# Group-interleaved row layout for the per-edge stores, static gathers in the relation-maximum phase, and a later add with wider window loads in the attention phase

A Trainium2 kernel in raw Bass, reviewed for correctness before it was run.

## The reference

~~~python
import numpy as np
import jax
import jax.numpy as jnp
def _softmax(x, axis=-1):
    return jax.nn.softmax(x, axis=axis)
def _gelu(x):
    return jax.nn.gelu(x, approximate=True)
def _silu(x):
    return jax.nn.silu(x)
def _sigmoid(x):
    return jax.nn.sigmoid(x)
def _layernorm(x, axis=-1, eps=1e-05):
    m = jnp.mean(x, axis=axis, keepdims=True)
    v = jnp.var(x, axis=axis, keepdims=True)
    return (x - m) / jnp.sqrt(v + eps)
def _scatter_add(tgt, idx, src, axis=0):
    return tgt.at[idx].add(src)
def _segment_sum(src, seg, n):
    return jax.ops.segment_sum(src, seg, n)
kernel_name = 'mk_gnn_preln_d2_gnn_r8_e932bb'
def setup_inputs(seed: int=0):
    np.random.seed(seed)
    _w = jnp.asarray
    def _rec_inputs():
        import jax
        import jax.numpy as jnp
        _gk = jax.random.key(seed)
        x = -0.000202 + 1 * jax.random.normal(jax.random.fold_in(_gk, 1), (6250, 128), jnp.float32)
        _s = jax.random.randint(jax.random.fold_in(_gk, 2), (50000,), 0, 6250, jnp.int32)
        _d = jax.random.randint(jax.random.fold_in(_gk, 3), (50000,), 0, 6250, jnp.int32)
        _loop = jnp.arange(6250, dtype=jnp.int32)
        src = jnp.concatenate([_s, _d, _loop])
        dst = jnp.concatenate([_d, _s, _loop])
        _o = jnp.argsort(dst, stable=True)
        src = src[_o]
        dst = dst[_o]
        edge_attr_64 = -8.62073e-06 + 0.999901 * jax.random.normal(jax.random.fold_in(_gk, 12), (106250, 64), jnp.float32)
        edge_type_4 = jax.random.randint(jax.random.fold_in(_gk, 14), (106250,), 0, 4, jnp.int32)
        return (x, src, dst, edge_attr_64, edge_type_4)
    x, src, dst, edge_attr_64, edge_type_4 = _rec_inputs()
    def _L0_gnn_setup():
        import jax, jax.numpy as jnp
        import numpy as np
        N = 6250
        E = 100000
        IN = 128
        OUT = 128
        R = 4
        H = 8
        D = OUT // H
        NEG_SLOPE = 0.2
        def _hgnn_forward(node_inp, edge_index, edge_type, W_rel, att_src_rel, att_dst_rel, bias_rel, W_self, W_cross, att_src_lang, att_dst_lang, bias_lang):
            src, dst = (edge_index[0], edge_index[1])
            def rel_gat(W, a_s, a_d, b, mask):
                x = (node_inp @ W).reshape(N, H, D)
                es = jnp.einsum('nhd,hd->nh', x, a_s)
                ed = jnp.einsum('nhd,hd->nh', x, a_d)
                logit = jax.nn.leaky_relu(es[src] + ed[dst], NEG_SLOPE)
                logit = jnp.where(mask[:, None], logit, -1e+30)
                mx = jax.ops.segment_max(logit, dst, num_segments=N)
                mx = jnp.maximum(mx, -1e+30)
                p = jnp.exp(logit - mx[dst]) * mask[:, None]
                den = jax.ops.segment_sum(p, dst, num_segments=N)
                alpha = p / jnp.where(den > 0, den, 1.0)[dst]
                msg = alpha[..., None] * x[src]
                out = jax.ops.segment_sum(msg, dst, num_segments=N)
                tmask = jax.ops.segment_sum(mask.astype(jnp.float32), dst, num_segments=N) > 0
                return (out.reshape(N, OUT) + b, tmask)
            rel_masks = edge_type[None, :] == jnp.arange(R)[:, None]
            rel_out, tmask = jax.vmap(rel_gat)(W_rel, att_src_rel, att_dst_rel, bias_rel, rel_masks)
            h = jax.nn.gelu(rel_out, approximate=False) @ W_cross
            S = node_inp @ W_self
            ent = jnp.concatenate([S[None], h], axis=0).reshape(R + 1, N, H, D)
            valid = jnp.concatenate([jnp.ones((1, N), bool), tmask], axis=0)
            ls = jnp.einsum('knhd,hd->knh', ent, att_src_lang)
            ld = jnp.einsum('nhd,hd->nh', ent[0], att_dst_lang)
            logit = jax.nn.leaky_relu(ls + ld[None], NEG_SLOPE)
            logit = jnp.where(valid[..., None], logit, -jnp.inf)
            alpha = jax.nn.softmax(logit, axis=0)
            out = jnp.einsum('knh,knhd->nhd', alpha, ent).reshape(N, OUT)
            return out + bias_lang
        key = jax.random.key(seed)
        ks = jax.random.split(key, 12)
        s = 0.05
        return {'node_inp': jax.random.normal(ks[0], (N, IN), dtype=jnp.float32), 'edge_index': jax.random.randint(ks[1], (2, E), 0, N), 'edge_type': jax.random.randint(ks[2], (E,), 0, R), 'W_rel': jax.random.normal(ks[3], (R, IN, OUT), dtype=jnp.float32) * s, 'att_src_rel': jax.random.normal(ks[4], (R, H, D), dtype=jnp.float32) * s, 'att_dst_rel': jax.random.normal(ks[5], (R, H, D), dtype=jnp.float32) * s, 'bias_rel': jax.random.normal(ks[6], (R, OUT), dtype=jnp.float32) * s, 'W_self': jax.random.normal(ks[7], (IN, OUT), dtype=jnp.float32) * s, 'W_cross': jax.random.normal(ks[8], (OUT, OUT), dtype=jnp.float32) * s, 'att_src_lang': jax.random.normal(ks[9], (H, D), dtype=jnp.float32) * s, 'att_dst_lang': jax.random.normal(ks[10], (H, D), dtype=jnp.float32) * s, 'bias_lang': jax.random.normal(ks[11], (OUT,), dtype=jnp.float32) * s}
    _L0_gnn_all = _L0_gnn_setup()
    _L0_gnn_in = {k: v for k, v in _L0_gnn_all.items() if k in ('W_rel', 'att_src_rel', 'att_dst_rel', 'bias_rel', 'W_self', 'W_cross', 'att_src_lang', 'att_dst_lang', 'bias_lang')}
    del _L0_gnn_all
    def _L1_gnn_setup():
        import jax, jax.numpy as jnp
        import numpy as np
        NEG_SLOPE = 0.01
        N_NODES = 12500
        N_EDGES = 62500
        IN_DIM, OUT_DIM, EF_DIM, EMB_DIM = (128, 128, 64, 256)
        def leaky_relu(x):
            return jnp.where(x >= 0, x, NEG_SLOPE * x)
        key = jax.random.key(seed)
        ks = jax.random.split(key, 8)
        s = 0.05
        nf = jax.random.normal(ks[0], (N_NODES, IN_DIM), dtype=jnp.float32)
        ef = jax.random.normal(ks[1], (N_EDGES, EF_DIM), dtype=jnp.float32)
        src = jax.random.randint(ks[2], (N_EDGES,), 0, N_NODES, dtype=jnp.int32)
        dst = jax.random.randint(ks[3], (N_EDGES,), 0, N_NODES, dtype=jnp.int32)
        We1 = jax.random.normal(ks[4], (2 * IN_DIM + EF_DIM, EMB_DIM), dtype=jnp.float32) * s
        We2 = jax.random.normal(ks[5], (EMB_DIM, OUT_DIM), dtype=jnp.float32) * s
        Wn1 = jax.random.normal(ks[6], (IN_DIM + OUT_DIM, EMB_DIM), dtype=jnp.float32) * s
        Wn2 = jax.random.normal(ks[7], (EMB_DIM, OUT_DIM), dtype=jnp.float32) * s
        return {'nf': nf, 'ef': ef, 'src': src, 'dst': dst, 'We1': We1, 'We2': We2, 'Wn1': Wn1, 'Wn2': Wn2}
    _L1_gnn_all = _L1_gnn_setup()
    _L1_gnn_in = {k: v for k, v in _L1_gnn_all.items() if k in ('We1', 'We2', 'Wn1', 'Wn2')}
    del _L1_gnn_all
    return {'x': x, 'src': src, 'dst': dst, 'edge_attr_64': edge_attr_64, 'edge_type_4': edge_type_4, 'L0_gnn_W_rel': _L0_gnn_in['W_rel'], 'L0_gnn_att_src_rel': _L0_gnn_in['att_src_rel'], 'L0_gnn_att_dst_rel': _L0_gnn_in['att_dst_rel'], 'L0_gnn_bias_rel': _L0_gnn_in['bias_rel'], 'L0_gnn_W_self': _L0_gnn_in['W_self'], 'L0_gnn_W_cross': _L0_gnn_in['W_cross'], 'L0_gnn_att_src_lang': _L0_gnn_in['att_src_lang'], 'L0_gnn_att_dst_lang': _L0_gnn_in['att_dst_lang'], 'L0_gnn_bias_lang': _L0_gnn_in['bias_lang'], 'L1_gnn_We1': _L1_gnn_in['We1'], 'L1_gnn_We2': _L1_gnn_in['We2'], 'L1_gnn_Wn1': _L1_gnn_in['Wn1'], 'L1_gnn_Wn2': _L1_gnn_in['Wn2']}
def reference(x, src, dst, edge_attr_64, edge_type_4, L0_gnn_W_rel, L0_gnn_att_src_rel, L0_gnn_att_dst_rel, L0_gnn_bias_rel, L0_gnn_W_self, L0_gnn_W_cross, L0_gnn_att_src_lang, L0_gnn_att_dst_lang, L0_gnn_bias_lang, L1_gnn_We1, L1_gnn_We2, L1_gnn_Wn1, L1_gnn_Wn2):
    import jax
    import jax.numpy as jnp
    def _L0_gnn_ref(node_inp, edge_index, edge_type, W_rel, att_src_rel, att_dst_rel, bias_rel, W_self, W_cross, att_src_lang, att_dst_lang, bias_lang):
        import jax, jax.numpy as jnp
        import numpy as np
        N = 6250
        E = 100000
        IN = 128
        OUT = 128
        R = 4
        H = 8
        D = OUT // H
        NEG_SLOPE = 0.2
        def _hgnn_forward(node_inp, edge_index, edge_type, W_rel, att_src_rel, att_dst_rel, bias_rel, W_self, W_cross, att_src_lang, att_dst_lang, bias_lang):
            src, dst = (edge_index[0], edge_index[1])
            def rel_gat(W, a_s, a_d, b, mask):
                x = (node_inp @ W).reshape(N, H, D)
                es = jnp.einsum('nhd,hd->nh', x, a_s)
                ed = jnp.einsum('nhd,hd->nh', x, a_d)
                logit = jax.nn.leaky_relu(es[src] + ed[dst], NEG_SLOPE)
                logit = jnp.where(mask[:, None], logit, -1e+30)
                mx = jax.ops.segment_max(logit, dst, num_segments=N)
                mx = jnp.maximum(mx, -1e+30)
                p = jnp.exp(logit - mx[dst]) * mask[:, None]
                den = jax.ops.segment_sum(p, dst, num_segments=N)
                alpha = p / jnp.where(den > 0, den, 1.0)[dst]
                msg = alpha[..., None] * x[src]
                out = jax.ops.segment_sum(msg, dst, num_segments=N)
                tmask = jax.ops.segment_sum(mask.astype(jnp.float32), dst, num_segments=N) > 0
                return (out.reshape(N, OUT) + b, tmask)
            rel_masks = edge_type[None, :] == jnp.arange(R)[:, None]
            rel_out, tmask = jax.vmap(rel_gat)(W_rel, att_src_rel, att_dst_rel, bias_rel, rel_masks)
            h = jax.nn.gelu(rel_out, approximate=False) @ W_cross
            S = node_inp @ W_self
            ent = jnp.concatenate([S[None], h], axis=0).reshape(R + 1, N, H, D)
            valid = jnp.concatenate([jnp.ones((1, N), bool), tmask], axis=0)
            ls = jnp.einsum('knhd,hd->knh', ent, att_src_lang)
            ld = jnp.einsum('nhd,hd->nh', ent[0], att_dst_lang)
            logit = jax.nn.leaky_relu(ls + ld[None], NEG_SLOPE)
            logit = jnp.where(valid[..., None], logit, -jnp.inf)
            alpha = jax.nn.softmax(logit, axis=0)
            out = jnp.einsum('knh,knhd->nhd', alpha, ent).reshape(N, OUT)
            return out + bias_lang
        return _hgnn_forward(node_inp, edge_index, edge_type, W_rel, att_src_rel, att_dst_rel, bias_rel, W_self, W_cross, att_src_lang, att_dst_lang, bias_lang)
    def _L1_gnn_ref(nf, ef, src, dst, We1, We2, Wn1, Wn2):
        import jax, jax.numpy as jnp
        import numpy as np
        NEG_SLOPE = 0.01
        N_NODES = 12500
        N_EDGES = 62500
        IN_DIM, OUT_DIM, EF_DIM, EMB_DIM = (128, 128, 64, 256)
        def leaky_relu(x):
            return jnp.where(x >= 0, x, NEG_SLOPE * x)
        src_full = jnp.concatenate([src, dst])
        dst_full = jnp.concatenate([dst, src])
        ef_full = jnp.concatenate([ef, ef], axis=0)
        edge_in = jnp.concatenate([nf[src_full], nf[dst_full], ef_full], axis=-1)
        msg = leaky_relu(edge_in @ We1) @ We2
        red = jax.ops.segment_sum(msg, dst_full, num_segments=nf.shape[0])
        node_in = jnp.concatenate([nf, red], axis=-1)
        out_nf = leaky_relu(node_in @ Wn1) @ Wn2
        return out_nf
    edge_index = jnp.stack([src, dst])
    h = jnp.maximum(_layernorm(x, axis=-1), 0.0)
    x = x + _L0_gnn_ref(h, edge_index, edge_type_4, L0_gnn_W_rel, L0_gnn_att_src_rel, L0_gnn_att_dst_rel, L0_gnn_bias_rel, L0_gnn_W_self, L0_gnn_W_cross, L0_gnn_att_src_lang, L0_gnn_att_dst_lang, L0_gnn_bias_lang)
    h = jnp.maximum(_layernorm(x, axis=-1), 0.0)
    x = x + _L1_gnn_ref(h, edge_attr_64, src, dst, L1_gnn_We1, L1_gnn_We2, L1_gnn_Wn1, L1_gnn_Wn2)
    return x
_drawn_inputs = setup_inputs
def setup_inputs(seed=0):
    import zlib
    import numpy as np
    out = dict(_drawn_inputs(seed))
    spreads = {}
    factors = {'L0_gnn_att_src_rel': 181.343,
     'L0_gnn_att_dst_rel': 200.0,
     'L0_gnn_bias_rel': 8.0,
     'L0_gnn_att_src_lang': 8.0,
     'L0_gnn_att_dst_lang': 101.879}
    for name, (base, spread) in spreads.items():
        noise = np.random.default_rng([zlib.crc32(name.encode()), seed]).standard_normal(out[name].shape)
        drawn = base * np.exp(spread * noise) if base else spread * noise
        out[name] = jnp.asarray(drawn.astype(out[name].dtype))
    for name, factor in factors.items():
        out[name] = (out[name] * factor).astype(out[name].dtype)
    return out
~~~

## The kernel before

This version passed the check below.

Parts that the change does not touch are left out, as marked.

~~~python
import concourse.bass as bass
from concourse import mybir
from contextlib import ExitStack
F32, I32, BF16 = mybir.dt.float32, mybir.dt.int32, mybir.dt.bfloat16
ALU = mybir.AluOpType
ACT = mybir.ActivationFunctionType
AX = mybir.AxisListType
ds = bass.ds
P = 128
N_NODES, N_EDGES = 6250, 106250
C = 128
R, H, D = 4, 8, 16
EF = 64
HID = 256
HW = D + 1
XR = H * HW
XW = XR + H
TILES = 50
NP = TILES * P
WIN = 64
WINDOWS = -(-N_NODES // WIN)
WSLOTS = NP // WIN
KWIN = 32
KWINDOWS = -(-N_NODES // KWIN)
KSLOTS = NP // KWIN
G = 8
U4 = 4
BLOCKS = -(-N_EDGES // P)
NB = -(-(BLOCKS + 1) // G) * G
SUM_ROWS = -(-(NP + P) // (4 * P)) * (4 * P)
STEPS = -(-(BLOCKS + WINDOWS - 1) // U4) * U4
KSTEPS = -(-(BLOCKS + KWINDOWS - 1) // U4) * U4
KC = -(-STEPS // P)
TERMS = 3
KKC = -(-KSTEPS // P)
KB = -(-NB // P)
RB, SB = 16, 8
STEP_TOP = (WINDOWS - 1) * 1024 + BLOCKS + 1
EPAD = BLOCKS * P + 2 * P
REC = 6
PAD_DST = 1 << 20
BIG = 1e30
SLOPE0, SLOPE1 = 0.2, 0.01
EPS = 1e-5
def flat(ap):
    return ap.rearrange("p a b -> p (a b)")
class Links:
# ... lines 48 to 57 left out
    def link(self, ins):
        self.mark(ins)
        self.wait()
def ticks(eng, groups, ring, depth, f):
    head = -(-(depth + ring) // ring) * ring
    full = groups - groups % ring
# ... lines 64 to 71 left out
def pipeline(eng, groups, ring, stages):
    def tick(t, h, has):
        for skew, f in stages:
            if has(skew):
                f(t - skew, (h - skew) % ring)
    ticks(eng, groups, ring, max(skew for skew, _ in stages), tick)
def past(j, n):
    return not isinstance(j, int) or j >= n
def filled(j, slot, ring, inc):
    return (j // ring + 1) * inc if isinstance(j, int) else (j - slot) * (inc // ring) + inc
class Chain:
# ... lines 83 to 90 left out
    def link(self, ins):
        self.mark(ins)
        self.eng.wait_ge(self.sem, self.j * self.per + self.n)
def settle(eng, K):
    eng.sem_inc(K.passed, 1)
def registers(nc, eng, engine, table, k, n, top, low=0):
    return nc.values_load_multi_w_load_instructions(table[0:1, ds(k, n)], engines=(engine,), min_val=low, max_val=top,
                                                    skip_runtime_bounds_check_because="the schedule bounds its values")[1]
class Windows:
    def __init__(self, nc, eng, engine, table, top, steps, ring, skew, low=0):
        self.get = lambda k, n: registers(nc, eng, engine, table, k, n, top, low)
        self.steps, self.ring, self.skew, self.held = steps, ring, skew, None
    def of(self, j, slot, lag=0, ahead=0):
        n, k = self.steps, j * self.steps - lag
        if isinstance(j, int):
# ... lines 106 to 111 left out
class Phase:
# ... lines 113 to 119 left out
    def sb(self, name, shape, dt=F32):
        return self.ctx.enter_context(self.nc.sbuf_tensor(f"{self.name}_{name}", shape, dt))
    def ps(self, name, shape):
# ... lines 123 to 125 left out
        t = self.ctx.enter_context(self.nc.psum_tensor(f"{self.name}_{name}", [shape[0], -(-n // 512) * 512], F32))
# ... lines 127 to 134 left out
    def sem(self, name):
        return self.ctx.enter_context(self.nc.semaphore(f"{self.name}_{name}"))
    def block(self):
        return self.ctx.enter_context(self.nc.Block())
def constants(nc, K):
    with Phase(nc, "const") as ph:
# ... lines 141 to 150 left out
        def _(pool):
            pool.iota(ramp_i[:, :], [[1, 256]], base=0, channel_multiplier=0).then_inc(s_iota, 1)
            pool.iota(part_i[:, :], [[0, 1]], base=0, channel_multiplier=1).then_inc(s_iota, 1)
            pool.iota(grid_i[:, :], [[1, KC]], base=0, channel_multiplier=KC).then_inc(s_iota, 1)
            pool.iota(kgrid_i[:, :], [[1, KKC]], base=0, channel_multiplier=KKC).then_inc(s_iota, 1)
            pool.iota(bgrid_i[:, :], [[1, KB]], base=0, channel_multiplier=KB).then_inc(s_iota, 1)
        @block.vector
        def _(dve):
            dve.wait_ge(s_iota, 5)
            L = K.setup.on(dve)
# ... lines 161 to 175 left out
class Plan:
    def __init__(self, ph, name, windows, kc):
        W = self.windows = windows
# ... lines 179 to 216 left out
def lists(nc, K, T):
    with Phase(nc, "list") as ph:
        NG = NB // G
        GE = G * P
        THR = 2 + TILES
# ... lines 222 to 246 left out
        inside = ph.sb("inside", [P, KKC, P])
        key = ph.sb("key", [P, KKC, P])
        key16 = ph.sb("key16", [P, KKC, P], BF16)
        inner = ph.sb("inner", [P, WINDOWS], I32)
        split = ph.sb("split", [P, WINDOWS])
        extra = ph.sb("extra", [P, KB, WINDOWS])
        more = ph.sb("more", [P, KB])
        ends = ph.sb("ends", [P, KB], I32)
        step_b = ph.sb("step_b", [P, KC])
        step_wb = ph.sb("step_wb", [P, KC], I32)
        plan, kplan = Plan(ph, "w", WINDOWS, KC), Plan(ph, "k", KWINDOWS, KKC)
        off_ps = ph.ps("off_ps", [P, 2 * P])
        tp_ps = [ph.ps(f"tp_ps{b}", [P, 4, P]) for b in range(4)]
        s_first, s_rec, s_made, s_get, s_row, s_st, s_off, s_tp, s_cp = (
            ph.sem(x) for x in ("first", "rec", "made", "get", "row", "st", "off", "tp", "cp"))
        AT_PAIRS, BEGIN, INDEX, AT_NODES, DIAG, STEPLIST, KEY, LOC = range(1, 9)
        block = ph.block()
        by_group = lambda t: t[:, :].rearrange("e (j u) -> e u j", u=G)
        by_step = lambda t, kc: t[:, :].rearrange("e (s k) -> e k s", k=kc)
# ... lines 266 to 280 left out
        def _(sp):
            sp.dma_start(first[:, :], T.first.to_broadcast([P, BLOCKS])).then_inc(s_first, 16)
            sp.dma_start(rec[:, :, :], T.rec[0:NB * P, :].rearrange("(j e) f -> j e f", e=GE)).then_inc(s_rec, 16)
            sp.wait_ge(s_row, 3)
            sp.dma_start(T.blk.rearrange("(j u) c -> j (u c)", u=G), rows[:, :, :, :].rearrange("j u f e -> j (u f e)")).then_inc(s_st, 16)
            sp.dma_start(T.srcs.rearrange("j (u e) -> j u e", u=G), rows[:, :, 0, :]).then_inc(s_st, 16)
            sp.wait_ge(s_made, BEGIN)
            sp.dma_start(T.begin, begin[:, :]).then_inc(s_st, 16)
            sp.wait_ge(s_st, 48)
            sp.wait_ge(s_made, STEPLIST)
            sp.dma_start(T.sched_w.rearrange("(p c) -> p c", c=KC), step_wb[:, :]).then_inc(s_st, 16)
            sp.dma_start(T.sched_e.rearrange("(p c) -> p c", c=KC), plan.e[:, :]).then_inc(s_st, 16)
            sp.dma_start(T.sched_l.rearrange("(p c) -> p c", c=KB), ends[:, :]).then_inc(s_st, 16)
            sp.dma_start(T.ksched_w.rearrange("(p c) -> p c", c=KKC), kplan.w[:, :]).then_inc(s_st, 16)
            sp.dma_start(T.ksched_e.rearrange("(p c) -> p c", c=KKC), kplan.e[:, :]).then_inc(s_st, 16)
            sp.wait_ge(s_st, 128)
            sp.wait_ge(s_made, LOC)
            sp.dma_start(T.key.rearrange("(p k) e -> p k e", k=KKC), key16[:, :, :]).then_inc(s_st, 16)
            sp.wait_ge(s_st, 144)
        @block.gpsimd
        def _(pool):
            pool.wait_ge(s_rec, 16)
            pool.tensor_copy(rows[:, :, 2, :], rec[:, :, 2].rearrange("j (u e) -> j u e", u=G)).then_inc(s_row, 1)
            for c in range(THR):
# ... lines 305 to 307 left out
                pool.indirect_dma_start(dst[:, c, :], None, T.dst,
                                        bass.IndirectOffsetOnAxis(ap=block_i[:, c:c + 1], axis=0)).then_inc(s_get, 16)
            pool.wait_ge(s_st, 48)
            pool.wait_ge(s_made, STEPLIST)
            settle(pool, K)
            for k in range(KKC):
                pool.indirect_dma_start(kstep[:, k, :, :].rearrange("p f e -> p (f e)"), None, T.blk,
                                        bass.IndirectOffsetOnAxis(ap=kplan.b[:, k:k + 1], axis=0)).then_inc(s_get, 16)
            for k in range(KC):
                pool.indirect_dma_start(step[:, k, :, :].rearrange("p f e -> p (f e)"), None, T.blk,
                                        bass.IndirectOffsetOnAxis(ap=plan.b[:, k:k + 1], axis=0)).then_inc(s_get, 16)
        @block.tensor
        def _(pe):
            pe.wait_ge(s_made, DIAG)
            pe.matmul(off_ps[:, :], K.ones[:, :], flat(diag[:, :, :]), start=True, stop=True).then_inc(s_off, 1)
            for g, (kind, ins, out, n) in enumerate(moves):
                if kind == 1:
# ... lines 325 to 327 left out
                elif kind == 4:
                    pe.wait_ge(s_get, 16 * (THR + KKC + KC))
                elif kind == 5:
                    pe.wait_ge(s_made, KEY)
# ... lines 332 to 339 left out
        def _(act):
            act.wait_ge(s_rec, 16)
            act.activation(rows[:, :, 0, :], rec[:, :, 0].rearrange("j (u e) -> j u e", u=G), ACT.Copy).then_inc(s_row, 1)
            for g, (kind, ins, out, n) in enumerate(moves):
                act.wait_ge(s_tp, g + 1)
                act.activation(out, tp_ps[g % 4][:, 0:len(ins), 0:n], ACT.Copy).then_inc(s_cp, 1)
        @block.vector
        def _(dve):
            L = K.setup.on(dve)
# ... lines 349 to 370 left out
            dve.tensor_scalar(begin[:, :], begin[:, :], -BIG, None, ALU.mult).then_inc(s_made, 1)
            dve.scalar_tensor_tensor(index[:, :], field(2), float(NP), field(0), ALU.mult, ALU.add).then_inc(s_made, 1)
            count(2, THR)
            dve.wait_ge(s_get, 16 * THR)
            position(0, 2)
            for c in range(2):
                L.mark(dve.tensor_scalar(diag[:, c, :], K.ident[:, :], edges[:, c:c + 1], None, ALU.mult))
            L.wait()
            dve.sem_inc(s_made, 1)
            dve.wait_ge(s_off, 1)
            L.link(dve.tensor_copy(off[:, :], off_ps[:, :]))
            L.link(dve.tensor_copy(off64[:, :], off[:, 0:2 * WINDOWS + 1:2]))
            kplan.pairs(dve, L, K, off[:, 0:KWINDOWS + 1], K.kgrid[:, :])
            plan.pairs(dve, L, K, off64[:, :], K.grid[:, :])
            L.link(dve.tensor_scalar(step_b[:, :], plan.bk[:, :], float(BLOCKS), 1.0, ALU.min, ALU.add))
            L.mark(dve.scalar_tensor_tensor(step_wb[:, :], plan.w[:, :], 1024.0, step_b[:, :], ALU.mult, ALU.add))
            L.link(dve.tensor_scalar(inner[:, :], off64[:, 0:WINDOWS], P - 1, None, ALU.bitwise_and))
            L.link(dve.scalar_tensor_tensor(split[:, :], inner[:, :], 0.0, plan.some[:, :], ALU.is_gt, ALU.mult))
            L.link(dve.tensor_tensor(extra[:, :, :], plan.first[:, :].unsqueeze(1).to_broadcast([P, KB, WINDOWS]),
                                     K.bgrid[:, :].unsqueeze(2).to_broadcast([P, KB, WINDOWS]), ALU.is_le))
            L.link(dve.tensor_tensor(extra[:, :, :], extra[:, :, :], split[:, :].unsqueeze(1).to_broadcast([P, KB, WINDOWS]), ALU.mult))
            L.link(dve.tensor_reduce(more[:, :], extra[:, :, :], AX.X, ALU.add))
            L.link(dve.scalar_tensor_tensor(ends[:, :], more[:, :], 1.0, K.bgrid[:, :], ALU.add, ALU.add))
            dve.sem_inc(s_made, 1)
            L.mark(dve.tensor_scalar(wbase[:, :], plan.w[:, :], float(WIN), None, ALU.mult))
            L.mark(dve.tensor_scalar(kbase[:, :], kplan.w[:, :], float(KWIN), None, ALU.mult))
            position(2, THR)
            L.mark(dve.tensor_scalar(K.last[:, :], edges[:, 2:THR], 1.0, 0.0, ALU.subtract, ALU.max))
            for c in range(TILES):
                L.link(dve.tensor_scalar(junk[:, 0:P], dst[:, 2 + c, :], thr0[:, c:c + 1], 0.0, ALU.is_equal, ALU.add,
                                         accum_out=K.has[:, c:c + 1]))
            L.link(dve.tensor_scalar(K.has[:, :], K.has[:, :], 1.0, None, ALU.min))
            dve.wait_ge(s_cp, 6)
            for r in range(R):
                L.mark(dve.tensor_scalar(K.outside[:, :, r], typT[:, :], float(r), -BIG, ALU.not_equal, ALU.mult))
            dve.wait_ge(s_get, 16 * (THR + KKC + KC))
            L.link(dve.tensor_tensor(kloc[:, :, :], kstep[:, :, 1, :], kbase[:, :].unsqueeze(2).to_broadcast([P, KKC, P]), ALU.subtract))
            L.mark(dve.tensor_scalar(inside[:, :, :], kloc[:, :, :], 0.0, None, ALU.is_ge))
# ... lines 409 to 413 left out
            dve.tensor_tensor(loc[:, :, :], step[:, :, 1, :], wbase[:, :].unsqueeze(2).to_broadcast([P, KC, P]),
                              ALU.subtract).then_inc(s_made, 1)
            dve.wait_ge(s_cp, len(moves))
            dve.wait_ge(s_made, LOC)
def node_inputs(nc, K, T):
    with Phase(nc, "node") as ph:
        NA = 2 * R + 2
        RH = R * H
        YS = 2 * RH
        YW = YS + C + 2 * H
# ... lines 424 to 464 left out
        def _(dve):
            L, M = Links(dve, s_v), K.setup.on(dve)
# ... lines 467 to 479 left out
            for q in range(2):
                half = slice(q * TILES // 2, (q + 1) * TILES // 2)
                dve.tensor_tensor(x[:, half, :], x[:, half, :],
                                  mean[:, half].unsqueeze(2).to_broadcast([P, TILES // 2, C]), ALU.subtract).then_inc(s_cent, 1)
            for q in range(2):
                half = slice(q * TILES // 2, (q + 1) * TILES // 2)
# ... lines 486 to 505 left out
        def _(act):
# ... lines 507 to 518 left out
            def evacuate(t, b):
# ... lines 520 to 522 left out
                act.activation(heads(rows[:, b, :, 0:XR])[:, :, :, 0:D],
                               x_ps[b][:, :, :].rearrange("p r (h d) -> p r h d", h=H), ACT.Copy).then_inc(s_rel, 1)
            pipeline(act, TILES, 2, [(0, normalize), (2, evacuate)])
        @block.tensor
# ... lines 527 to 544 left out
                    pe.wait_ge(s_small, t - 1)
                pe.matmul(flat(x_ps[b][:, :, :]), hT[:, b, :], flat(w_rel[:, :, :]), start=True, stop=True)
                pe.matmul(y_ps[b][:, :], hT[:, b, :], w_y[:, :], start=True, stop=True).then_inc(s_prod, 1)
            pipeline(pe, TILES, 2, [(0, transpose), (1, products)])
def relation_maxima(nc, K, T):
    with Phase(nc, "max") as ph:
        GROUPS = NB // G
        RG = 4
        RH = R * H
        idx = ph.sb("idx", [P, RG, G], I32)
        xe = ph.sb("xe", [P, RG, G, XW])
        begin = ph.sb("begin", [RH, 2, G * P])
        m = ph.sb("m", [P, 2, G, RH])
        run = ph.sb("run", [RH, 2, G * P])
        runT = ph.sb("runT", [P, RG, G, RH])
        srcf = ph.sb("srcf", [P, NB])
        real = ph.sb("real", [P, 1])
        src = ph.sb("src", [P, 2, G, P])
        junk = ph.sb("junk", [P, G, P], BF16)
        dup = ph.sb("dup", [P, G])
        rowf = ph.sb("rowf", [P, G])
        mT_ps = [ph.ps(f"mT_ps{b}", [RH, G * P]) for b in range(2)]
        runT_ps = [ph.ps(f"runT_ps{b}", [P, G, RH]) for b in range(2)]
        s_xe = [ph.sem(f"xe{b}") for b in range(RG)]
        s_xst = [ph.sem(f"xst{b}") for b in range(RG)]
        s_rst = [ph.sem(f"rst{b}") for b in range(RG)]
        s_beg = [ph.sem(f"beg{b}") for b in range(2)]
        s_src = [ph.sem(f"src{b}") for b in range(2)]
        s_idx, s_m, s_tr, s_scan, s_bk, s_rt, s_dup = (
            ph.sem(n) for n in ("idx", "m", "tr", "scan", "bk", "rt", "dup"))
        block = ph.block()
        xrows = T.xe.rearrange("(j u e) c -> j e u c", u=G, e=P)
        rrows = T.run.rearrange("(j u e) c -> j e u c", u=G, e=P)
        @block.sync
        def _(sp):
            def store_rows(j, b):
                sp.wait_ge(s_xe[b], filled(j, b, RG, 16 * G))
                settle(sp, K)
                sp.dma_start(xrows[ds(j, 1), :, :, :].rearrange("j e u c -> (j e) u c"), xe[:, b, :, :]).then_inc(s_xst[b], 16)
            def store_runs(j, b):
                sp.wait_ge(s_rt, j + 1)
                sp.dma_start(rrows[ds(j, 1), :, :, :].rearrange("j e u c -> (j e) u c"), runT[:, b, :, :]).then_inc(s_rst[b], 16)
            pipeline(sp, GROUPS, RG, [(1, store_rows), (3, store_runs)])
            for b in range(RG):
                sp.wait_ge(s_xst[b], 16 * (GROUPS // RG))
                sp.wait_ge(s_rst[b], 16 * (GROUPS // RG))
        @block.gpsimd
        def _(pool):
            def gather(j, b):
                pool.wait_ge(s_idx, j + 1)
                if past(j, RG):
                    pool.wait_ge(s_m, j - RG + 1)
                    pool.wait_ge(s_xst[b], filled(j, b, RG, 16) - 16)
                settle(pool, K)
                for u in range(G):
                    pool.indirect_dma_start(xe[:, b, u, :], None, T.rows,
                                            bass.IndirectOffsetOnAxis(ap=idx[:, b, u:u + 1], axis=0)).then_inc(s_xe[b], 16)
            pipeline(pool, GROUPS, RG, [(0, gather)])
        @block.vector
        def _(dve):
            L = K.setup.on(dve)
            end = slice(BLOCKS - 1, BLOCKS)
            L.mark(dve.tensor_copy(srcf[:, :], K.bsrc[:, :]))
            L.link(dve.tensor_scalar(real[:, :], K.part[:, :], float(N_EDGES - (BLOCKS - 1) * P), None, ALU.is_lt))
            L.link(dve.scalar_tensor_tensor(srcf[:, end], srcf[:, end], 1.0, real[:, :], ALU.add, ALU.mult))
            L.mark(dve.tensor_scalar(srcf[:, end], srcf[:, end], 1.0, None, ALU.subtract))
            L.link(dve.memset(srcf[:, BLOCKS:NB], -1.0))
            def separate(j, b):
                dve.wait_ge(s_xe[b], filled(j, b, RG, 16 * G))
                if past(j, 2):
                    dve.wait_ge(s_tr, j - 1)
                dve.tensor_tensor(m[:, b % 2, :, :].rearrange("p g (r h) -> p g r h", r=R),
                                  xe[:, b, :, XR:XW].unsqueeze(2).to_broadcast([P, G, R, H]),
                                  K.outside[:, ds(j * G, G), :].unsqueeze(3).to_broadcast([P, G, R, H]),
                                  ALU.add).then_inc(s_m, 1)
            def scan(j, b):
                dve.wait_ge(s_tr, j + 1)
                dve.wait_ge(s_beg[b % 2], filled(j, b, 2, 16) if isinstance(j, int) else (j - b % 2) * 8 + 16)
                if past(j, 1):
                    dve.wait_ge(s_scan, j)
                if past(j, 2):
                    dve.wait_ge(s_bk, j - 1)
                first = isinstance(j, int) and j == 0
                dve.tensor_tensor_scan(run[:, b % 2, :], begin[:, b % 2, :], mT_ps[b % 2][:, :],
                                       -BIG if first else run[:, 1 - b % 2, G * P - 1:G * P],
                                       ALU.add, ALU.max).then_inc(s_scan, 1)
            def firsts(j, b):
                dve.wait_ge(s_src[b % 2], filled(j, b, 2, 16) if isinstance(j, int) else (j - b % 2) * 8 + 16)
                for u in range(G):
                    last = dve.scalar_tensor_tensor(junk[:, u, :], src[:, b % 2, u, :], srcf[:, ds(j * G + u, 1)], K.upto[:, :],
                                                    ALU.is_equal, ALU.mult, accum_out=dup[:, u:u + 1])
                last.then_inc(s_dup, 1)
                dve.wait_ge(s_dup, j * 4 + 1)
                dve.tensor_scalar(dup[:, :], dup[:, :], 1.0, None, ALU.is_equal).then_inc(s_dup, 1)
                dve.wait_ge(s_dup, j * 4 + 2)
                dve.scalar_tensor_tensor(rowf[:, :], srcf[:, ds(j * G, G)], K.trash[:, 0:1], dup[:, :], ALU.subtract, ALU.mult).then_inc(s_dup, 1)
                dve.wait_ge(s_dup, j * 4 + 3)
                dve.tensor_scalar(K.sidx[:, ds(j * G, G)], rowf[:, :], K.trash[:, 0:1], None, ALU.add).then_inc(s_dup, 1)
            pipeline(dve, GROUPS, RG, [(2, scan), (1, separate), (2, firsts)])
            dve.wait_ge(s_dup, 4 * GROUPS)
            K.setup.wait()
        @block.scalar
        def _(act):
            def indices(j, b):
                if past(j, RG):
                    act.wait_ge(s_xe[b], filled(j, b, RG, 16 * G) - 16 * G)
                act.activation(idx[:, b, :], K.index[:, ds(j * G, G)], ACT.Copy).then_inc(s_idx, 1)
            def begins(j, b):
                if past(j, 2):
                    act.wait_ge(s_scan, j - 1)
                    settle(act, K)
                act.dma_start(begin[:, b % 2, :], T.begin[ds(j, 1), :].to_broadcast([RH, G * P])).then_inc(s_beg[b % 2], 16)
            def sources(j, b):
                if past(j, 2):
                    act.wait_ge(s_dup, (j - 1) * 4)
                    settle(act, K)
                act.dma_start(src[:, b % 2, :, :].rearrange("p u e -> p (u e)"),
                              T.srcs[ds(j, 1), :].to_broadcast([P, G * P])).then_inc(s_src[b % 2], 16)
            def move_back(j, b):
                act.wait_ge(s_bk, j + 1)
                if past(j, RG):
                    act.wait_ge(s_rst[b], filled(j, b, RG, 16) - 16)
                act.activation(runT[:, b, :, :], runT_ps[b % 2][:, :, :], ACT.Copy).then_inc(s_rt, 1)
            pipeline(act, GROUPS, RG, [(0, indices), (3, move_back), (1, begins), (1, sources)])
        @block.tensor
        def _(pe):
            def transpose(j, b):
                pe.wait_ge(s_m, j + 1)
                if past(j, 2):
                    pe.wait_ge(s_scan, j - 1)
                settle(pe, K)
                for u in range(G):
                    last = pe.transpose(mT_ps[b % 2][:, u * P:(u + 1) * P], m[:, b % 2, u, :], K.ident[:, :])
                last.then_inc(s_tr, 1)
            def back(j, b):
                pe.wait_ge(s_scan, j + 1)
                if past(j, 2):
                    pe.wait_ge(s_rt, j - 1)
                settle(pe, K)
                for u in range(G):
                    last = pe.transpose(runT_ps[b % 2][:, u, :], run[:, b % 2, u * P:(u + 1) * P], K.ident[0:RH, 0:RH])
                last.then_inc(s_bk, 1)
            pipeline(pe, GROUPS, RG, [(2, back), (1, transpose)])
def node_maxima(nc, K, T, acc):
    with Phase(nc, "top") as ph:
        CH = 10
# ... lines 691 to 698 left out
        KQ = P // KWIN
# ... lines 700 to 704 left out
        def _(sp):
            sp.dma_start(K.reg_kw[:, :], T.ksched_w.rearrange("(a s) -> a s", a=1)).then_inc(s_w, 16)
            sp.dma_start(K.reg_ke[:, :], T.ksched_e.rearrange("(a s) -> a s", a=1)).then_inc(s_w, 16)
            sp.wait_ge(s_w, w_all)
        @block.gpsimd
        def _(pool):
            for t in range(TILES):
                pool.indirect_dma_start(run[:, t, :], None, T.run,
                                        bass.IndirectOffsetOnAxis(ap=K.last[:, t:t + 1], axis=0)).then_inc(s_run, 16)
        @block.vector
        def _(dve):
            L = K.setup.on(dve)
# ... lines 717 to 746 left out
def relation_attention(nc, K, T, acc):
    with Phase(nc, "att") as ph:
        U, RG = U4, 4
        GROUPS = KSTEPS // U
# ... lines 751 to 765 left out
        s_xe = [ph.sem(f"xe{b}") for b in range(RG)]
        s_kr = [ph.sem(f"kr{b}") for b in range(RG)]
        s_key, s_kh, s_away, s_kT, s_dst, s_sc, s_arg, s_p, s_px, s_sum, s_acc = (
            ph.sem(n) for n in ("key", "kh", "away", "kT", "dst", "sc", "arg", "p", "px", "sum", "acc"))
        block = ph.block()
        key = T.key.rearrange("(j u) e -> j (u e)", u=U)
        @block.sync
        def _(sp):
            def load(j, b):
                e = registers(nc, sp, mybir.EngineType.SP, K.reg_ke, j * U, U, BLOCKS * P)
                if past(j, RG):
                    sp.wait_ge(s_px, j - RG + 1)
                    settle(sp, K)
                for u in range(U):
                    sp.dma_start(xe[:, b, u, :], T.xe[ds(e[u], P), :]).then_inc(s_xe[b], 16)
            pipeline(sp, GROUPS, RG, [(1, load)])
        @block.gpsimd
        def _(pool):
            def keyhots(j, b):
                if past(j, RG):
                    pool.wait_ge(s_sum, (j - RG + 1) * U)
                pool.wait_ge(s_key, j + 1)
                settle(pool, K)
                for u in range(U):
                    pool.tensor_scalar(keyhot[:, b, u, :], K.ramp[:, 1:P + 1], keys[:, b, u:u + 1], None,
                                       ALU.is_equal).then_inc(s_kh, 1)
            pipeline(pool, GROUPS, RG, [(1, keyhots)])
        @block.vector
        def _(dve):
            windows = Windows(nc, dve, mybir.EngineType.DVE, K.reg_kw, KWINDOWS - 1, U, RG, 5)
            def select(j, b, step):
                if step == -1:
                    dve.wait_ge(s_dst, j + 1)
                    if past(j, 1):
                        dve.wait_ge(s_arg, j)
                    dve.tensor_reduce(dv[:, :, :], dst_ps[b % 2][:, :, :].rearrange("p u (t c) -> p u c t", t=TERMS),
                                      AX.X, ALU.add).then_inc(s_sc, 1)
                elif step == 0:
                    dve.wait_ge(s_xe[b], filled(j, b, RG, 16 * U))
                    dve.wait_ge(s_sc, j * 3 + 1)
                    dve.tensor_tensor(logit[:, :, :], xe[:, b, :, XR:XW], dv[:, :, 0:H], ALU.add).then_inc(s_sc, 1)
                elif step == 1:
                    dve.wait_ge(s_sc, j * 3 + 2)
                    dve.scalar_tensor_tensor(leaky[:, :, :], logit[:, :, :], SLOPE0, logit[:, :, :], ALU.mult, ALU.max).then_inc(s_sc, 1)
                else:
                    dve.wait_ge(s_sc, j * 3 + 3)
                    if past(j, RG):
                        dve.wait_ge(s_p, j - RG + 1)
                    dve.tensor_tensor(arg[:, b, :, :], leaky[:, :, :], dv[:, :, H:S2], ALU.subtract).then_inc(s_arg, 1)
            def weigh(j, b):
                dve.wait_ge(s_p, j + 1)
# ... lines 817 to 821 left out
                                         ALU.min, ALU.mult).then_inc(s_px, 1)
            def add(j, b, u, w):
                dve.wait_ge(s_sum, j * U + u // 2 * 2 + 2)
                if u or past(j, 1):
                    dve.wait_ge(s_acc, j * U + u)
                dst = acc[:, ds(w, 1), :].rearrange("n a c -> n (a c)")
                dve.tensor_tensor(dst, dst, sum_ps[b % 2][u // 2][:, u % 2, :], ALU.add).then_inc(s_acc, 1)
            def tick(t, h, has):
                slot = lambda skew: (h - skew) % RG
                if has(5):
                    w = windows.of(t - 5, slot(5))
                for u in range(U):
                    if has(5):
                        add(t - 5, slot(5), u, w[u])
                    if has(4) and u == 1:
                        weigh(t - 4, slot(4))
                    if has(3):
                        select(t - 3, slot(3), u - 1)
            ticks(dve, GROUPS, RG, 5, tick)
            dve.wait_ge(s_acc, KSTEPS)
        @block.scalar
        def _(act):
            def exponentials(j, b):
                act.wait_ge(s_arg, j + 1)
                if past(j, RG):
                    act.wait_ge(s_px, j - RG + 1)
                act.activation(p[:, b, :, :], arg[:, b, :, :], ACT.Exp).then_inc(s_p, 1)
            def keep(j, b):
                if past(j, RG):
                    act.wait_ge(s_kh, (j - RG + 1) * U)
                act.activation(keys[:, b, :], K.key[:, ds(j * U, U)], ACT.Copy).then_inc(s_key, 1)
            def load(j, b):
                if past(j, RG):
# ... lines 855 to 857 left out
            def spread(j, b):
                act.wait_ge(s_kr[b], filled(j, b, RG, 16))
                if past(j, 1):
                    act.wait_ge(s_kT, j)
# ... lines 862 to 888 left out
def node_update(nc, K, T, acc):
    with Phase(nc, "upd") as ph:
        CH = 4
        bias = ph.sb("bias", [P, C])
        RT = 4
# ... lines 894 to 937 left out
    with Phase(nc, "mix") as ph:
        M = R + 1
        RG = 4
        CR = C + H
# ... lines 942 to 975 left out
        def _(pool):
# ... lines 977 to 980 left out
            def residual(t, b):
                pool.wait_ge(s_in[b], filled(t, b, RG, 64))
                if past(t, RG):
                    pool.wait_ge(s_out, t - RG + 1)
# ... lines 985 to 1007 left out
        def _(dve):
            dve.wait_ge(s_w, w_all)
            dve.tensor_scalar(adiag[:, :], K.headmask[:, :], att[:, 2 * R:2 * R + 1], None, ALU.mult).then_inc(s_adiag, 1)
            dve.tensor_scalar(hide[:, :, :], K.valid[:, :, :], 1.0, BIG, ALU.subtract, ALU.mult).then_inc(s_adiag, 1)
            dve.wait_ge(s_fold, 1)
            dve.tensor_copy(w_c[:, C:CR], f_ps[:, :]).then_inc(s_adiag, 1)
            dve.wait_ge(s_adiag, 2)
            c, e, f = Chain(dve, s_c, 4), Chain(dve, s_gend, 5), Chain(dve, s_stat, 4)
            def logits(t, b, step):
                if step == 0:
                    dve.wait_ge(s_ent, t + 1)
                    if past(t, 1):
                        dve.wait_ge(s_arg, t)
                    dve.wait_ge(s_in[b], filled(t, b, RG, 64))
                    c.group(t)
                    ins = dve.tensor_tensor(t1[:, :, :], ls[:, b, :, :],
                                            ld[:, b, :].unsqueeze(1).to_broadcast([P, M, H]), ALU.add)
                else:
# ... lines 1026 to 1033 left out
                    else:
                        dve.tensor_tensor(al[:, b % 2, :, :], t1[:, :, :], top[:, :].unsqueeze(1).to_broadcast([P, M, H]),
                                          ALU.subtract).then_inc(s_arg, 1)
                        return
                c.mark(ins)
# ... lines 1039 to 1063 left out
            def statistics(t, b, step):
# ... lines 1065 to 1072 left out
                else:
                    dve.wait_ge(s_stat, t * 4 + 2)
                    f.mark(dve.tensor_copy(K.mean[:, ds(t, 1)], mv[:, 0:1]))
                    f.mark(dve.tensor_scalar(K.var[:, ds(t, 1)], mv[:, 1:2], EPS, None, ALU.add))
            def tick(t, h, has):
                for step in range(6):
                    if has(0) and step < 5:
# ... lines 1080 to 1087 left out
        def _(act):
            def move(t, b):
# ... lines 1090 to 1092 left out
                act.activation(gT[:, b % 2, :].rearrange("f (r q n) -> f q r n", r=R, n=KWIN),
                               gT_ps[b % 2][:, :].rearrange("f (q r n) -> f q r n", r=R, n=KWIN), ACT.Copy).then_inc(s_gTs, 1)
            def entries(t, b):
                act.wait_ge(s_h, t + 1)
# ... lines 1097 to 1130 left out
def edge_inputs(nc, K, T, h1T):
    with Phase(nc, "edgein") as ph:
        XCH = 10
# ... lines 1134 to 1168 left out
        def _(dve):
            L = K.setup.on(dve)
# ... lines 1171 to 1195 left out
        def _(act):
# ... lines 1197 to 1204 left out
            def evacuate(t, b):
                act.wait_ge(s_ab, t + 1)
                if past(t, 2):
                    act.wait_ge(s_st[b], (t - b) * 8)
                act.activation(ab[:, b, :], ab_ps[b][:, :], ACT.Copy).then_inc(s_abs, 1)
            pipeline(act, TILES, 2, [(0, normalize), (2, evacuate)])
        @block.tensor
        def _(pe):
# ... lines 1213 to 1222 left out
            def products(t, b):
                pe.wait_ge(s_hTs, t + 1)
                if past(t, 2):
                    pe.wait_ge(s_abs, t - 1)
                pe.matmul(ab_ps[b][:, :], hT[:, b, :], flat(w[:, :, :]), start=True, stop=True).then_inc(s_ab, 1)
            pipeline(pe, TILES, 2, [(0, transpose), (1, products)])
def edge_messages(nc, K, T, fwd):
    with Phase(nc, "msg") as ph:
        U, RG = 4, 4
        GROUPS = STEPS // U
        SUM_LAG, ADD_LAG = 2, 3
# ... lines 1234 to 1258 left out
        def _(sp):
# ... lines 1260 to 1264 left out
            def features(j, b):
# ... lines 1266 to 1269 left out
                for u in range(U):
                    sp.dma_start(lt[WIN:P, b, u, :], T.efT[:, ds(e[u], P)]).then_inc(s_ef[b], 16)
            def windows(j, b):
                step = registers(nc, sp, mybir.EngineType.SP, K.reg_s, j * U, U, STEP_TOP, 1)
                if past(j, 2):
# ... lines 1275 to 1280 left out
        def _(pool):
            LEAD = 3
# ... lines 1283 to 1298 left out
            for k in range(NB + RB):
# ... lines 1300 to 1303 left out
                if k < NB:
                    pool.indirect_dma_start(ga[:, (k + 1) % RB, :], None, T.ab,
                                            bass.IndirectOffsetOnAxis(ap=K.bsrc[:, k:k + 1], axis=0)).then_inc(s_ga[k % 4], 16)
            for k in range(BLOCKS - 2, BLOCKS):
                pool.wait_ge(s_sum[k % 4], (k // 4 + 1) * 16)
# ... lines 1309 to 1552 left out
def build(nc, T):
    inner = lambda name, shape, dt=F32: nc.dram_tensor(name, shape, dt, kind="Internal").ap()
# ... lines 1555 to 1559 left out
    with Phase(nc, "k") as ph:
        K = Namespace()
# ... lines 1562 to 1598 left out
def kernel(x, src, dst, edge_attr_64, edge_type_4, L0_gnn_W_rel, L0_gnn_att_src_rel, L0_gnn_att_dst_rel, L0_gnn_bias_rel,
# ... lines 1600 to 1628 left out
    T = Namespace()
    for name, a in given.items():
        T.__dict__[name] = nc.dram_tensor(f"in_{name}", a.shape, mybir.dt.from_np(a.dtype), kind="ExternalInput").ap()
    inner = lambda name, shape, dt=F32: nc.dram_tensor(name, shape, dt, kind="Internal").ap()
# ... lines 1633 to 1637 left out
    T.out = nc.dram_tensor("out", (NP, C), F32, kind="ExternalOutput").ap()
# ... lines 1639 to 1642 left out
~~~

## The change

The per-edge tables `T.xe` and `T.run` change from block-major to partition-major within each group of eight blocks, so that each partition stores one long contiguous run per DMA. The schedule `T.ksched_e` and the node pointers `K.last` are rewritten to the new row numbers, and the attention loads step by `G` rows. The maximum phase unrolls its gathers over `K.index` and drops the index copies on ScalarE. In the attention phase the accumulator add moves one tick later, and the window registers are fetched for eight groups at a time instead of four.

~~~diff
--- before.py
+++ after.py
@@ -34,8 +34,9 @@
 TERMS = 3
 KKC = -(-KSTEPS // P)
 KB = -(-NB // P)
 RB, SB = 16, 8
+KROW_TOP = (NB // G - 1) * G * P + G - 1
 STEP_TOP = (WINDOWS - 1) * 1024 + BLOCKS + 1
 EPAD = BLOCKS * P + 2 * P
 REC = 6
 PAD_DST = 1 << 20
@@ -252,8 +253,12 @@
         extra = ph.sb("extra", [P, KB, WINDOWS])
         more = ph.sb("more", [P, KB])
         ends = ph.sb("ends", [P, KB], I32)
         step_b = ph.sb("step_b", [P, KC])
+        inrow = ph.sb("inrow", [P, KKC], I32)
+        krow = ph.sb("krow", [P, KKC], I32)
+        lblk = ph.sb("lblk", [P, TILES], I32)
+        lpart = ph.sb("lpart", [P, TILES], I32)
         step_wb = ph.sb("step_wb", [P, KC], I32)
         plan, kplan = Plan(ph, "w", WINDOWS, KC), Plan(ph, "k", KWINDOWS, KKC)
         off_ps = ph.ps("off_ps", [P, 2 * P])
         tp_ps = [ph.ps(f"tp_ps{b}", [P, 4, P]) for b in range(4)]
@@ -291,9 +296,9 @@
             sp.dma_start(T.sched_w.rearrange("(p c) -> p c", c=KC), step_wb[:, :]).then_inc(s_st, 16)
             sp.dma_start(T.sched_e.rearrange("(p c) -> p c", c=KC), plan.e[:, :]).then_inc(s_st, 16)
             sp.dma_start(T.sched_l.rearrange("(p c) -> p c", c=KB), ends[:, :]).then_inc(s_st, 16)
             sp.dma_start(T.ksched_w.rearrange("(p c) -> p c", c=KKC), kplan.w[:, :]).then_inc(s_st, 16)
-            sp.dma_start(T.ksched_e.rearrange("(p c) -> p c", c=KKC), kplan.e[:, :]).then_inc(s_st, 16)
+            sp.dma_start(T.ksched_e.rearrange("(p c) -> p c", c=KKC), krow[:, :]).then_inc(s_st, 16)
             sp.wait_ge(s_st, 128)
             sp.wait_ge(s_made, LOC)
             sp.dma_start(T.key.rearrange("(p k) e -> p k e", k=KKC), key16[:, :, :]).then_inc(s_st, 16)
             sp.wait_ge(s_st, 144)
@@ -381,10 +386,12 @@
             L.link(dve.tensor_copy(off[:, :], off_ps[:, :]))
             L.link(dve.tensor_copy(off64[:, :], off[:, 0:2 * WINDOWS + 1:2]))
             kplan.pairs(dve, L, K, off[:, 0:KWINDOWS + 1], K.kgrid[:, :])
             plan.pairs(dve, L, K, off64[:, :], K.grid[:, :])
+            L.mark(dve.tensor_scalar(inrow[:, :], kplan.b[:, :], G - 1, None, ALU.bitwise_and))
             L.link(dve.tensor_scalar(step_b[:, :], plan.bk[:, :], float(BLOCKS), 1.0, ALU.min, ALU.add))
             L.mark(dve.scalar_tensor_tensor(step_wb[:, :], plan.w[:, :], 1024.0, step_b[:, :], ALU.mult, ALU.add))
+            L.mark(dve.scalar_tensor_tensor(krow[:, :], inrow[:, :], float(1 - P), kplan.e[:, :], ALU.mult, ALU.add))
             L.link(dve.tensor_scalar(inner[:, :], off64[:, 0:WINDOWS], P - 1, None, ALU.bitwise_and))
             L.link(dve.scalar_tensor_tensor(split[:, :], inner[:, :], 0.0, plan.some[:, :], ALU.is_gt, ALU.mult))
             L.link(dve.tensor_tensor(extra[:, :, :], plan.first[:, :].unsqueeze(1).to_broadcast([P, KB, WINDOWS]),
                                      K.bgrid[:, :].unsqueeze(2).to_broadcast([P, KB, WINDOWS]), ALU.is_le))
@@ -394,9 +401,13 @@
             dve.sem_inc(s_made, 1)
             L.mark(dve.tensor_scalar(wbase[:, :], plan.w[:, :], float(WIN), None, ALU.mult))
             L.mark(dve.tensor_scalar(kbase[:, :], kplan.w[:, :], float(KWIN), None, ALU.mult))
             position(2, THR)
-            L.mark(dve.tensor_scalar(K.last[:, :], edges[:, 2:THR], 1.0, 0.0, ALU.subtract, ALU.max))
+            L.link(dve.tensor_scalar(K.last[:, :], edges[:, 2:THR], 1.0, 0.0, ALU.subtract, ALU.max))
+            L.mark(dve.tensor_scalar(lblk[:, :], K.last[:, :], 7, G - 1, ALU.arith_shift_right, ALU.bitwise_and))
+            L.link(dve.tensor_scalar(lpart[:, :], K.last[:, :], P - 1, None, ALU.bitwise_and))
+            L.link(dve.scalar_tensor_tensor(K.last[:, :], lblk[:, :], float(1 - P), K.last[:, :], ALU.mult, ALU.add))
+            L.mark(dve.scalar_tensor_tensor(K.last[:, :], lpart[:, :], float(G - 1), K.last[:, :], ALU.mult, ALU.add))
             for c in range(TILES):
                 L.link(dve.tensor_scalar(junk[:, 0:P], dst[:, 2 + c, :], thr0[:, c:c + 1], 0.0, ALU.is_equal, ALU.add,
                                          accum_out=K.has[:, c:c + 1]))
             L.link(dve.tensor_scalar(K.has[:, :], K.has[:, :], 1.0, None, ALU.min))
@@ -550,9 +561,8 @@
     with Phase(nc, "max") as ph:
         GROUPS = NB // G
         RG = 4
         RH = R * H
-        idx = ph.sb("idx", [P, RG, G], I32)
         xe = ph.sb("xe", [P, RG, G, XW])
         begin = ph.sb("begin", [RH, 2, G * P])
         m = ph.sb("m", [P, 2, G, RH])
         run = ph.sb("run", [RH, 2, G * P])
@@ -569,38 +579,38 @@
         s_xst = [ph.sem(f"xst{b}") for b in range(RG)]
         s_rst = [ph.sem(f"rst{b}") for b in range(RG)]
         s_beg = [ph.sem(f"beg{b}") for b in range(2)]
         s_src = [ph.sem(f"src{b}") for b in range(2)]
-        s_idx, s_m, s_tr, s_scan, s_bk, s_rt, s_dup = (
-            ph.sem(n) for n in ("idx", "m", "tr", "scan", "bk", "rt", "dup"))
+        s_m, s_tr, s_scan, s_bk, s_rt, s_dup = (
+            ph.sem(n) for n in ("m", "tr", "scan", "bk", "rt", "dup"))
         block = ph.block()
-        xrows = T.xe.rearrange("(j u e) c -> j e u c", u=G, e=P)
-        rrows = T.run.rearrange("(j u e) c -> j e u c", u=G, e=P)
+        xrows = T.xe.rearrange("(j e u) c -> j e (u c)", u=G, e=P)
+        rrows = T.run.rearrange("(j e u) c -> j e (u c)", u=G, e=P)
         @block.sync
         def _(sp):
             def store_rows(j, b):
                 sp.wait_ge(s_xe[b], filled(j, b, RG, 16 * G))
                 settle(sp, K)
-                sp.dma_start(xrows[ds(j, 1), :, :, :].rearrange("j e u c -> (j e) u c"), xe[:, b, :, :]).then_inc(s_xst[b], 16)
+                sp.dma_start(xrows[ds(j, 1), :, :].rearrange("j e c -> (j e) c"), flat(xe[:, b, :, :])).then_inc(s_xst[b], 16)
             def store_runs(j, b):
                 sp.wait_ge(s_rt, j + 1)
-                sp.dma_start(rrows[ds(j, 1), :, :, :].rearrange("j e u c -> (j e) u c"), runT[:, b, :, :]).then_inc(s_rst[b], 16)
+                sp.dma_start(rrows[ds(j, 1), :, :].rearrange("j e c -> (j e) c"), flat(runT[:, b, :, :])).then_inc(s_rst[b], 16)
             pipeline(sp, GROUPS, RG, [(1, store_rows), (3, store_runs)])
             for b in range(RG):
                 sp.wait_ge(s_xst[b], 16 * (GROUPS // RG))
                 sp.wait_ge(s_rst[b], 16 * (GROUPS // RG))
         @block.gpsimd
         def _(pool):
-            def gather(j, b):
-                pool.wait_ge(s_idx, j + 1)
-                if past(j, RG):
+            for j in range(GROUPS):
+                b = j % RG
+                if j >= RG:
                     pool.wait_ge(s_m, j - RG + 1)
                     pool.wait_ge(s_xst[b], filled(j, b, RG, 16) - 16)
-                settle(pool, K)
+                    settle(pool, K)
                 for u in range(G):
+                    k = j * G + u
                     pool.indirect_dma_start(xe[:, b, u, :], None, T.rows,
-                                            bass.IndirectOffsetOnAxis(ap=idx[:, b, u:u + 1], axis=0)).then_inc(s_xe[b], 16)
-            pipeline(pool, GROUPS, RG, [(0, gather)])
+                                            bass.IndirectOffsetOnAxis(ap=K.index[:, k:k + 1], axis=0)).then_inc(s_xe[b], 16)
         @block.vector
         def _(dve):
             L = K.setup.on(dve)
             end = slice(BLOCKS - 1, BLOCKS)
@@ -644,12 +654,8 @@
             dve.wait_ge(s_dup, 4 * GROUPS)
             K.setup.wait()
         @block.scalar
         def _(act):
-            def indices(j, b):
-                if past(j, RG):
-                    act.wait_ge(s_xe[b], filled(j, b, RG, 16 * G) - 16 * G)
-                act.activation(idx[:, b, :], K.index[:, ds(j * G, G)], ACT.Copy).then_inc(s_idx, 1)
             def begins(j, b):
                 if past(j, 2):
                     act.wait_ge(s_scan, j - 1)
                     settle(act, K)
@@ -664,9 +670,9 @@
                 act.wait_ge(s_bk, j + 1)
                 if past(j, RG):
                     act.wait_ge(s_rst[b], filled(j, b, RG, 16) - 16)
                 act.activation(runT[:, b, :, :], runT_ps[b % 2][:, :, :], ACT.Copy).then_inc(s_rt, 1)
-            pipeline(act, GROUPS, RG, [(0, indices), (3, move_back), (1, begins), (1, sources)])
+            pipeline(act, GROUPS, RG, [(3, move_back), (1, begins), (1, sources)])
         @block.tensor
         def _(pe):
             def transpose(j, b):
                 pe.wait_ge(s_m, j + 1)
@@ -771,14 +777,14 @@
         key = T.key.rearrange("(j u) e -> j (u e)", u=U)
         @block.sync
         def _(sp):
             def load(j, b):
-                e = registers(nc, sp, mybir.EngineType.SP, K.reg_ke, j * U, U, BLOCKS * P)
+                e = registers(nc, sp, mybir.EngineType.SP, K.reg_ke, j * U, U, KROW_TOP)
                 if past(j, RG):
                     sp.wait_ge(s_px, j - RG + 1)
                     settle(sp, K)
                 for u in range(U):
-                    sp.dma_start(xe[:, b, u, :], T.xe[ds(e[u], P), :]).then_inc(s_xe[b], 16)
+                    sp.dma_start(xe[:, b, u, :], T.xe[ds(e[u], P, step=G), :]).then_inc(s_xe[b], 16)
             pipeline(sp, GROUPS, RG, [(1, load)])
         @block.gpsimd
         def _(pool):
             def keyhots(j, b):
@@ -791,9 +797,9 @@
                                        ALU.is_equal).then_inc(s_kh, 1)
             pipeline(pool, GROUPS, RG, [(1, keyhots)])
         @block.vector
         def _(dve):
-            windows = Windows(nc, dve, mybir.EngineType.DVE, K.reg_kw, KWINDOWS - 1, U, RG, 5)
+            windows = Windows(nc, dve, mybir.EngineType.DVE, K.reg_kw, KWINDOWS - 1, U, 2 * RG, 6)
             def select(j, b, step):
                 if step == -1:
                     dve.wait_ge(s_dst, j + 1)
                     if past(j, 1):
@@ -827,18 +833,18 @@
                 dst = acc[:, ds(w, 1), :].rearrange("n a c -> n (a c)")
                 dve.tensor_tensor(dst, dst, sum_ps[b % 2][u // 2][:, u % 2, :], ALU.add).then_inc(s_acc, 1)
             def tick(t, h, has):
                 slot = lambda skew: (h - skew) % RG
-                if has(5):
-                    w = windows.of(t - 5, slot(5))
+                if has(6):
+                    w = windows.of(t - 6, (h - 6) % (2 * RG))
                 for u in range(U):
-                    if has(5):
-                        add(t - 5, slot(5), u, w[u])
+                    if has(6):
+                        add(t - 6, slot(6), u, w[u])
                     if has(4) and u == 1:
                         weigh(t - 4, slot(4))
                     if has(3):
                         select(t - 3, slot(3), u - 1)
-            ticks(dve, GROUPS, RG, 5, tick)
+            ticks(dve, GROUPS, 2 * RG, 6, tick)
             dve.wait_ge(s_acc, KSTEPS)
         @block.scalar
         def _(act):
             def exponentials(j, b):
~~~

## The check

The check is the build for the chip, then a run in the instruction-level simulator with its race detector on. The run must end, and the outputs must be finite and agree with the reference within bounds. The ways it can end:

A. it passes
B. a data race: two accesses to the same memory (SBUF, PSUM or DRAM) that nothing orders, a PSUM bank conflict among them
C. a semaphore race: a wait that different increments can meet, or an increment or clear that is not ordered with a wait and can change what the wait sees
D. deadlock or hang: instructions wait on each other for ever, whether the build finds the cycle, the simulator stops, or the run times out
E. NaN or inf turns up in an output or on the way
F. wrong values: finite, but they differ from the reference by more than the check allows
G. a read of memory that was never written or still holds another tile's data, or an access out of bounds
H. the build refuses the kernel: no space, an operand or instruction that the hardware rules do not allow, or a check of the builder such as low-precision accumulation
I. the chip stops the program with an error

## The review, before the run

**Row arithmetic.** With `(j e u)`, edge e of block k = 8j+u lives at row 1024j + 8e + u.
- The store sends `flat(xe[:, b, :, :])`, partition e and offset u·XW + c, to exactly that row. `runT` goes the same way.
- The schedule is `krow = e + (b & 7)·(1 − 128)`. With e = 128b this gives 1024j + u.
- BLOCKS = 831 and NB = 832, so the largest b is 831 and the largest krow is 103·1024 + 7, equal to `KROW_TOP`.
- The last row read is 105479 + 127·8 = 106495 = NB·P − 1, which is in bounds.
- This needs `kplan.e = 128·kplan.b`. `Plan` is not shown, but the old bound `BLOCKS * P` and the use of `kplan.b` as a row of `T.blk` agree with it.
- `K.last`: last − 127u + 7e turns 1024j + 128u + e into 1024j + u + 8e. All values stay below 2^24, so fp32 arithmetic is exact.

**Order inside the list phase.**
- `inrow` is marked and then covered by the link on `step_b`, before `krow` reads it.
- `krow` is marked before several links that precede the `sem_inc` for STEPLIST. SP waits for STEPLIST before storing it.
- The first `K.last` write became a link. `lblk` and `lpart` complete at the next link, the in-place write is a link, and the last mark is covered by the loop over `K.has`.
- The four new tiles need under 600 bytes per partition.

**Gathers in the maximum phase.**
- Slot b is refilled only after `s_m >= j-RG+1` and `s_xst[b] >= 16*(j//4)`. Those cover the DVE reader and the storing DMA.
- Each of the 26 uses of a slot adds 128 to `s_xe[b]`. Both waiters have passed before the next use can increment, so no wait can be met early.
- The first four groups have no wait. They read `K.index` and `T.rows`, finished in earlier phases; `node_maxima` starts its gathers the same way.
- `s_idx` has no users left. The ACT pipeline still has depth 3.
- `K.index` must be int32, since the copy that could have converted it is gone. Its allocation is hidden; `K.bsrc` is used directly in this way.

**Attention ticks.** GROUPS = 257.
- With ring 8 and depth 6, `head` is 16 and `full` is 256. The loop covers ticks 16 to 255 and the tail is static.
- `(h - skew) % RG` still equals j % 4, because 8 is a multiple of 4. `filled` and the parity for `sum_ps` therefore hold.
- Deadlock: assuming two-deep `sum_ps`, sum(j) on PE needs add(j−2). DVE now runs that add at tick j+4, after select(j+1, −1), which needs dst(j+1).
- The old code already ran select(j+1, −1) before weigh(j), and sum(j) needs weigh(j). PE must therefore already issue dst(j+1) before sum(j), and no new cycle appears.
- If weigh(j) waits for sum(j−2) or sum(j−1), those need add(j−4) or add(j−3), finished by tick j+3.
- `add` still waits on `s_sum` for its own group and on `s_acc` for its predecessor, so accumulator read-modify-writes stay ordered.

**Numerics.** The same values are summed in the same order. Every row of `T.xe` and `T.run` within the 104 groups is still written.

**Least trusted.** The builder-facing parts deserve the least trust. `T.xe[ds(e[u], P, step=G), :]` passes only if the slice bound is taken at the last element; start + size·step would give 106503, above 106496. `Windows` with ring 8 probably holds 32 registers on DVE instead of 16, and the register budget is not visible. Neither shows a definite fault.

Chances: A 80%, B 3%, C 1%, D 3%, E 1%, F 3%, G 2%, H 6%, I 1%.

Forecast: A

## The result

The version passed the check. It also gave the right result on a Trainium2 chip.

## Which parts matter

Each of these was run through the same check:

- the change without its part at lines 295 to 398 (from `sp.dma_start(T.ksched_e.rearrange("(p c) -> p c", c=KKC), kplan.e[:, :`) of the kernel before: produced NaN or inf ("NonfiniteError: dt.float32@att_arg_set:[[128, 128], [1, 32]]_acted has 768 nonfinite elements, 18.75%")
- the change without its part at lines 554 to 586 (from `idx = ph.sb("idx", [P, RG, G], I32)`) of the kernel before: produced NaN or inf ("NonfiniteError: dt.float32@att_arg_set:[[128, 128], [1, 32]]_acted has 952 nonfinite elements, 23.2421875%")

## Why

**The two halves of the new layout.** The stores now follow `T.xe.rearrange("(j e u) c -> j e (u c)", u=G, e=P)`. Edge e of block 8j+u therefore sits at row 1024j + 8e + u, for `T.xe` and `T.run` alike. Every reader must use the same formula, and two pointer tables carry it.

For the attention load, `krow` is `kplan.e` plus (b & 7)·(1 − 128). With e = 128b = 1024j + 128u this is 1024j + u. `T.xe[ds(e[u], P, step=G), :]` then gives partition p row 1024j + u + 8p, which is edge p of that block. The largest start is 103·1024 + 7 = 105479, equal to `KROW_TOP`, and the last row is 106495 = NB·P − 1.

For the node maxima, `K.last` becomes last − 127u + 7p, which maps 1024j + 128u + p to 1024j + 8p + u.

**What the runs with a part left out decide.** Both left one half of this agreement in place.
- Without lines 295 to 398, the pointers stayed in block order while the stores and the `step=G` of the attention load were interleaved. The run stopped with 768 nonfinite elements at `att_arg_set`.
- Without lines 554 to 586, the stores stayed in block order while the pointers were interleaved. The run stopped at the same place with 952.

So each half needs the other. The likely path is the `ACT.Exp` in `exponentials`, which acts on `arg`. A wrong row of `T.run` can hold a running maximum from before the relation has appeared, about −1e30. Subtracting it makes the argument huge, and the exponential overflows. In the first run a load that starts at block 830's old row, 106240, would end at row 107256, past NB·P. Unwritten rows do not explain the second run: its pointers stay within the NB·P rows, and the block-order stores write all of them. The message does not name the values, so the path itself is inferred. Neither run separates `krow` from `K.last`.

**Order on VectorE.** `K.last` is written three times, the last two in place.
- The first write was a mark and is now `L.link(...)`, because `lblk` and `lpart` read it next.
- `lpart` is a link too, so both helpers are complete before the first in-place add.
- That add is also a link, so the last one reads its result.
- `inrow` is only marked, but the link on `step_b` stands before `krow`.

Leaving the first write as a mark would let the shift read `K.last` with no wait (not run).

**Static gathers.** Slot b is refilled after `pool.wait_ge(s_m, j - RG + 1)` and `pool.wait_ge(s_xst[b], filled(j, b, RG, 16) - 16)`. These cover its reader on VectorE and the DMA that stores it. Each use adds 16·8 = 128 to `s_xe[b]`, and both waiters have passed before the next use starts, so no wait is met by a later group. Dropping the `s_xst` wait would let a gather overwrite rows still being stored (not run).

**The later add.** The skew of 6 and the ring of 8 appear together in `Windows(...)`, `windows.of(...)` and `ticks(...)`. With 257 groups, head is 16 and full is 256. Buffer slots still use `% RG`, and 8 is a multiple of 4, so each slot stays j % 4. Each add keeps its waits on `s_sum` and `s_acc`, so adds into `acc` stay in sequence. In tick j+4, `select(j+1, -1)` stands before the adds of group j−2 with u = 1 to 3. The tick is therefore safe only if TensorE issues the dst products of j+1 before the sums of j. The earlier version already needed that order, because `weigh(j)` stood behind the same `select`.

**What stays open.** The passing run shows that the stepped slice, the integer index and the 32 window values were accepted together. No run isolates the later add, the static gathers or the register count.

## On a chip

The Trainium skill's page "VectorE: DVE Perf Modes" reports stale same-engine reads on silicon where no semaphore stands between two consecutive dependent instructions, so the waits right behind the first two writes of `K.last` matter there. Here the chip also gave the right result, which agrees with the links around `K.last` and `krow` in the code. Nothing shown says whether the change is faster.

## The review in hindsight

The forecast was right. The deciding step was the row arithmetic: it derived 1024j + 8e + u from the store and then checked `krow` and `K.last` against that formula with numbers. The two runs with a part left out show that this agreement is what the result hangs on. The deadlock step was also sound: it argued from the unchanged position of `weigh` behind `select(j+1, −1)` that no new cycle could arise.

The review named the stepped slice and the 32 window registers as least trusted; it made the first depend on how the slice bound is taken and said that the register budget was not visible. The passing run closes both.

One real weakness is that it never asked how an addressing slip would show. It put wrong values (3%) above NaN or inf (1%), yet both mismatched layouts stopped on nonfinite values first. The large attention factors, the `-BIG` mask and the `ACT.Exp` pointed that way.

## What to carry to other kernels

When a stored layout changes, write down the new row formula once and check every pointer table and every strided read against it, with the largest index worked out. Both runs with only one side changed failed. Where the rows feed a maximum that is subtracted before an exponential, a wrong row can show up as inf or NaN rather than as a modest error. When an index is rewritten in place on VectorE, check that a wait stands between each write and every later instruction that reads it.
